# A change to a kernel

A Trainium2 kernel in Tile for eight cores. Each change is traced through the code before it is run; then its result is given, and at the end why.

## The inputs

From the reference program:

~~~python
kernel_name = 'mk_adaln_d1_jaxref_r8_2581e8'
~~~

The reference program's inputs, by name, type and shape, before any split over the cores:

~~~text
L0_attn_x: bfloat16 [16, 512, 128]
L0_attn_Wq: bfloat16 [128, 128]
L0_attn_bq: bfloat16 [128]
L0_attn_Wk: bfloat16 [128, 128]
L0_attn_bk: bfloat16 [128]
L0_attn_Wv: bfloat16 [128, 128]
L0_attn_bv: bfloat16 [128]
L0_attn_Wo: bfloat16 [128, 128]
L0_attn_bo: bfloat16 [128]
L0_attn_ln_g: bfloat16 [128]
L0_attn_ln_b: bfloat16 [128]
L0_ffn_router_w: bfloat16 [128, 8]
L0_ffn_w_in: bfloat16 [8, 128, 128]
L0_ffn_b_in: bfloat16 [8, 128]
L0_ffn_w_out: bfloat16 [8, 128, 128]
L0_ffn_b_out: bfloat16 [8, 128]
L0_c: bfloat16 [16, 128]
L0_wmod: bfloat16 [128, 768]
~~~

## The kernel

This version passes the check below.

~~~python
import concourse.bass as bass
import concourse.tile as tile
from concourse import mybir
from concourse.libnrt import (
    PhysicalAddress,
    get_dma_mask_from_physical,
    logical_to_physical_core_id,
)
F32 = mybir.dt.float32
BF16 = mybir.dt.bfloat16
ACT = mybir.ActivationFunctionType
ALU = mybir.AluOpType
AX = mybir.AxisListType
ENG = mybir.EngineType
N_CORES = 8
S = 2
P = 128
J = 4
JH = 2
C = 128
H = 16
D = 8
E = 8
T = J * P
EPS = 1e-5
def input_shard_spec():
    mesh = ("core_a", "core_b", "hbm")
    return {"L0_attn_x": (mesh, None, None), "L0_c": (mesh, None)}
def kernel(tc, ins, outs):
    nc = tc.nc
    out = outs[0]
    pe, act, dve, pool_e, sp = nc.tensor, nc.scalar, nc.vector, nc.gpsimd, nc.sync
    with (
        tc.tile_pool(name="sb", bufs=1) as sb,
        tc.tile_pool(name="work", bufs=2) as wk,
        tc.tile_pool(name="hbuf", bufs=4) as hb,
        tc.psum_pool(name="ps", bufs=1) as ps,
    ):
        def bank(s, i, name, shape=(P, 512), dt=F32):
            return ps.tile(list(shape), dt, name=name, tag=f"bank{s}{i}")
        act.preload_act_table_set("natural_log_exp_and_others")
        x_sb = sb.tile([P, S, J, C], BF16, name="x_sb")
        wnat = sb.tile([P, 4, C], BF16, name="wnat")
        colb = sb.tile([P, 16], BF16, name="colb")
        cT = sb.tile([P, S], BF16, name="cT")
        wmod = sb.tile([P, 6 * C], BF16, name="wmod")
        rw = sb.tile([P, E], BF16, name="rw")
        w_in = sb.tile([P, E, C], BF16, name="w_in")
        w_out = sb.tile([P, E, C], BF16, name="w_out")
        b_out = sb.tile([E, C], BF16, name="b_out")
        land = sb.tile([P, N_CORES, S, J, C], BF16, name="land")
        x_in = ins["L0_attn_x"]
        def col(n):
            return ins[n].rearrange("(c o) -> c o", o=1)
        act.dma_start(out=cT[:], in_=ins["L0_c"].rearrange("s c -> c s"))
        sp.dma_start(out=x_sb[:, 0], in_=x_in[0].rearrange("(p j) c -> p j c", j=J))
        act.dma_start(out=wmod[:], in_=ins["L0_wmod"][:, :])
        sp.dma_start(out=wnat[:, 0, :], in_=ins["L0_attn_Wk"][:, :])
        sp.dma_start(out=wnat[:, 1, :], in_=ins["L0_attn_Wq"][:, :])
        sp.dma_start(out=x_sb[:, 1], in_=x_in[1].rearrange("(p j) c -> p j c", j=J))
        sp.dma_start(out=wnat[:, 2, :], in_=ins["L0_attn_Wv"][:, :])
        sp.dma_start(out=colb[:, 12:13], in_=col("L0_attn_bq"))
        sp.dma_start(out=colb[:, 13:14], in_=col("L0_attn_bv"))
        sp.dma_start(out=wnat[:, 3, :], in_=ins["L0_attn_Wo"][:, :])
        sp.dma_start(out=colb[:, 10:11], in_=col("L0_attn_ln_g"))
        sp.dma_start(out=colb[:, 11:12], in_=col("L0_attn_ln_b"))
        sp.dma_start(out=colb[:, 14:15], in_=col("L0_attn_bo"))
        sp.dma_start(out=w_out[:], in_=ins["L0_ffn_w_out"].rearrange("e h d -> h e d"))
        sp.dma_start(out=w_in[:], in_=ins["L0_ffn_w_in"].rearrange("e d h -> d e h"))
        sp.dma_start(out=rw[:], in_=ins["L0_ffn_router_w"][:, :])
        sp.dma_start(out=colb[:, 0:8], in_=ins["L0_ffn_b_in"].rearrange("e h -> h e"))
        sp.dma_start(out=b_out[:], in_=ins["L0_ffn_b_out"][:, :])
        ci = sb.tile([P, 2, P], BF16, name="ci")
        cmat, ident = ci[:, 0, :], ci[:, 1, :]
        eps = sb.tile([P, 1], F32, name="eps")
        inv_c = sb.tile([P, P], BF16, name="inv_c")
        headones = sb.tile([P, H], BF16, name="headones")
        spread = sb.tile([P, J, H, D], BF16, name="spread")
        dve.memset(ident, 1.0)
        dve.memset(eps[:], EPS)
        dve.memset(headones[:], 1.0)
        dve.memset(spread[:], 1.0)
        dve.memset(inv_c[:], 1.0 / C)
        nqm, gates, vs = [], [], []
        for s in range(S):
            nqm.append(sb.tile([P, P], BF16, name=f"nqm{s}"))
            dve.memset(nqm[s][:, J * H :], 0.0)
            vs.append(sb.tile([P, J, C + 1], BF16, name=f"v{s}"))
            dve.memset(vs[s][:, :, C : C + 1], 1.0)
        inv_blk = sb.tile([P, J, P], BF16, name="inv_blk")
        dve.memset(inv_blk[:], 0.0)
        for j in range(J):
            dve.memset(inv_blk[:, j, 32 * j : 32 * j + 32], 1.0 / C)
        hsel = sb.tile([P, J, 2, J, H], BF16, name="hsel")
        dve.memset(hsel[:], 0.0)
        zeros = sb.tile([P, P], BF16, name="zeros")
        dve.memset(zeros[:], 0.0)
        for s in range(S):
            gates.append(sb.tile([P, J, P], BF16, name=f"gates{s}"))
            dve.memset(gates[s][:], 0.0)
        bo_s = sb.tile([P, S, C], BF16, name="bo_s")
        dve.memset(bo_s[:], 0.0)
        pool_e.affine_select(out=ident, in_=ident, pattern=[[-1, P]], compare_op=ALU.is_equal,
                             fill=0.0, base=0, channel_multiplier=1)
        pool_e.affine_select(out=headones[:], in_=headones[:], pattern=[[-D, H]], compare_op=ALU.is_ge,
                             fill=0.0, base=0, channel_multiplier=1)
        pool_e.affine_select(out=headones[:], in_=headones[:], pattern=[[D, H]], compare_op=ALU.is_ge,
                             fill=0.0, base=D - 1, channel_multiplier=-1)
        ident4 = ident.unsqueeze(1).to_broadcast([P, J, P])
        xn = [sb.tile([P, J, C], BF16, name=f"xn{s}") for s in range(S)]
        ln1 = [None] * S
        def stats1(s):
            st = wk.tile([P, J, 6], F32, name="st")
            mv = wk.tile([P, J, 2], F32, name="mv")
            rstd = wk.tile([P, J], F32, name="rstd")
            for j in range(J):
                dve.bn_stats(out=st[:, j, :], in_=x_sb[:, s, j, :])
            for j in range(J):
                dve.bn_aggr(out=mv[:, j, :], in_=st[:, j, :])
            act.activation(out=rstd[:], in_=mv[:, :, 1], func=ACT.Ln, bias=eps[:])
            act.activation(out=rstd[:], in_=rstd[:], func=ACT.Exp, scale=-0.5)
            ln1[s] = (mv, rstd)
        def norm1(s, j, eng):
            mv, rstd = ln1[s]
            eng.tensor_scalar(out=xn[s][:, j, :], in0=x_sb[:, s, j, :], scalar1=mv[:, j, 0:1],
                              scalar2=rstd[:, j : j + 1], op0=ALU.subtract, op1=ALU.mult)
        stats1(0)
        cm = sb.tile([P, S], F32, name="cm")
        dve.tensor_scalar(out=cm[:], in0=cT[:], scalar1=-80.0, scalar2=None, op0=ALU.max)
        act.activation(out=cm[:], in_=cm[:], func=ACT.Exp, scale=-1.0)
        dve.tensor_scalar(out=cm[:], in0=cm[:], scalar1=1.0, scalar2=None, op0=ALU.add)
        dve.reciprocal(out=cm[:], in_=cm[:])
        sil = sb.tile([P, S], F32, name="sil")
        dve.tensor_tensor(out=sil[:], in0=cm[:], in1=cT[:], op=ALU.mult)
        sc = sb.tile([P, 2, S], BF16, name="sc")
        dve.tensor_copy(out=sc[:, 0, :], in_=sil[:])
        dve.tensor_tensor(out=sc[:, 1, :], in0=sil[:], in1=sc[:, 0, :], op=ALU.subtract)
        mod_ps = bank(1, 3, "mod_ps", (P, 5, S))
        for blk in range(5):
            for part in range(2):
                pe.matmul(mod_ps[:, blk, :], lhsT=wmod[:, blk * C : (blk + 1) * C], rhs=sc[:, part, :],
                          start=part == 0, stop=part == 1)
        modc = sb.tile([P, 5, S], F32, name="modc")
        dve.tensor_copy(out=modc[:], in_=mod_ps[:])
        dve.tensor_scalar(out=modc[:, 1::3, :], in0=modc[:, 1::3, :], scalar1=1.0, scalar2=None, op0=ALU.add)
        sa_c, ca_c, ga_c, sb_c, cb_c = (modc[:, i, :] for i in range(5))
        for j in range(J):
            norm1(0, j, pool_e if j == 3 else dve)
        wT_ps = bank(1, 2, "wT_ps", (P, 4, C), BF16)
        for i in range(3):
            pe.transpose(wT_ps[:, i, :], wnat[:, i, :], ident)
        wT = sb.tile([P, 4, C], BF16, name="wT")
        act.copy(out=wT[:, 0:3, :], in_=wT_ps[:, 0:3, :])
        WK, WQ, WV, WO = (wT[:, i, :] for i in range(4))
        cols = sb.tile([P, 16], F32, name="cols")
        dve.tensor_copy(out=cols[:, 10:15], in_=colb[:, 10:15])
        g_c, lb_c, bq_c = cols[:, 10:11], cols[:, 11:12], cols[:, 12:13]
        stats1(1)
        for j in range(J):
            norm1(1, j, pool_e if j >= 2 else dve)
        pool_e.affine_select(out=spread[:], in_=spread[:], pattern=[[-H, J], [-1, H], [0, D]],
                             compare_op=ALU.is_equal, fill=0.0, base=0, channel_multiplier=1)
        mask = sb.tile([P, H, D], BF16, name="mask")
        pool_e.tensor_copy(out=mask[:], in_=headones[:].unsqueeze(2).to_broadcast([P, H, D]))
        maskf = mask[:].rearrange("p h d -> p (h d)")
        for j in range(J):
            pool_e.tensor_copy(out=hsel[:, j, :, j, :], in_=headones[:].unsqueeze(1).to_broadcast([P, 2, H]))
        pool_e.tensor_tensor(out=cmat, in0=ident, in1=inv_c[:], op=ALU.subtract)
        bv_ps = bank(1, 1, "bv_ps", (P, C))
        pe.matmul(bv_ps[:], lhsT=colb[:, 13:14].to_broadcast([P, P]), rhs=ident, start=True, stop=True)
        bvm = sb.tile([P, C], F32, name="bvm")
        dve.tensor_tensor(out=bvm[:], in0=maskf, in1=bv_ps[:], op=ALU.mult)
        prep = {}
        def prep_wo():
            gt = sb.tile([P, S], F32, name="gt")
            dve.scalar_tensor_tensor(out=gt[:], in0=ga_c, scalar=-1.0, in1=ga_c, op0=ALU.mult, op1=ALU.max)
            gs = sb.tile([P, S], F32, name="gs")
            dve.tensor_scalar(out=gs[:], in0=ga_c, scalar1=0.0, scalar2=2.0, op0=ALU.is_ge, op1=ALU.mult)
            dve.tensor_scalar(out=gt[:], in0=gt[:], scalar1=0.25, scalar2=None, op0=ALU.max)
            gac = sb.tile([P, S], F32, name="gac")
            dve.scalar_tensor_tensor(out=gac[:], in0=gs[:], scalar=-1.0, in1=gt[:], op0=ALU.add, op1=ALU.mult)
            prep["gac"] = gac
            wog = sb.tile([P, S, C], BF16, name="wog")
            wo2 = sb.tile([P, S, 2, C], BF16, name="wo2")
            rhsM = sb.tile([P, S, 3, C], BF16, name="rhsM")
            wo2_ps = bank(1, 0, "wo2_ps", (P, S, 2, C))
            for s in range(S):
                pool_e.tensor_scalar(out=wog[:, s, :], in0=wnat[:, 3, :], scalar1=gac[:, s : s + 1], scalar2=None,
                                     op0=ALU.mult)
                pool_e.tensor_copy(out=rhsM[:, s, 0, :], in_=cmat)
                pe.matmul(wo2_ps[:, s].rearrange("p a c -> p (a c)"), lhsT=wog[:, s, :],
                          rhs=ci[:].rearrange("p a c -> p (a c)"), start=True, stop=True)
            act.activation(out=wo2[:], in_=wo2_ps[:], func=ACT.Copy, scale=g_c)
            wo3_ps = bank(1, 1, "wo3_ps", (P, S, 2, C))
            pe.matmul(wo3_ps[:].rearrange("p s a c -> p (s a c)"), lhsT=cmat,
                      rhs=wo2[:].rearrange("p s a c -> p (s a c)"), start=True, stop=True)
            act.copy(out=rhsM[:, :, 1:3, :], in_=wo3_ps[:])
            prep["rhsM"] = rhsM
        def prep_x():
            gac = prep["gac"]
            woT_ps = bank(1, 2, "woT_ps", (P, C), BF16)
            pe.transpose(woT_ps[:], wnat[:, 3, :], ident)
            act.copy(out=WO, in_=woT_ps[:])
            bp_ps = bank(1, 3, "bp_ps", (P, 1))
            pe.matmul(bp_ps[:], lhsT=WO, rhs=colb[:, 11:12], start=True, stop=True)
            bp = sb.tile([P, S], F32, name="bp")
            dve.scalar_tensor_tensor(out=bp[:], in0=cols[:, 14:15].to_broadcast([P, S]), scalar=bp_ps[:], in1=gac[:],
                                     op0=ALU.add, op1=ALU.mult)
            prep["bp"] = bp
            prep["xbT"] = sb.tile([P, S, J, P], BF16, name="xbT")
        def prep_xbT(s):
            xt_ps = bank(s, 3, "xt_ps", (P, J, P), BF16)
            for j in range(J):
                pe.transpose(xt_ps[:, j, :], x_sb[:, s, j, :], ident)
            act.activation(out=prep["xbT"][:, s], in_=xt_ps[:], func=ACT.Identity, bias=prep["bp"][:, s : s + 1])
        def prep_ffn():
            gb_ps = bank(1, 1, "gb_ps", (P, S, C))
            for s in range(S):
                for part in range(2):
                    pe.matmul(gb_ps[:, s, :], lhsT=sc[:, part, s : s + 1].to_broadcast([P, P]),
                              rhs=wmod[:, 5 * C :], start=part == 0, stop=part == 1)
            sgn = sb.tile([P, S, C], F32, name="sgn")
            dve.tensor_scalar(out=sgn[:], in0=gb_ps[:], scalar1=0.0, scalar2=0.5, op0=ALU.is_ge, op1=ALU.subtract)
            grow = sb.tile([P, S, C], F32, name="grow")
            act.activation(out=grow[:], in_=gb_ps[:], func=ACT.Abs, scale=2.0)
            dve.scalar_tensor_tensor(out=grow[:], in0=grow[:], scalar=0.5, in1=sgn[:], op0=ALU.max, op1=ALU.mult)
            wo_s = sb.tile([P, S, E, C], BF16, name="wo_s")
            for s in range(S):
                pool_e.tensor_tensor(out=wo_s[:, s], in0=w_out[:],
                                     in1=grow[:, s : s + 1, :].to_broadcast([P, E, C]), op=ALU.mult)
                pool_e.tensor_tensor(out=bo_s[0:E, s, :], in0=b_out[:], in1=grow[0:E, s, :], op=ALU.mult)
            prep["wo_s"] = wo_s
            sbb = sb.tile([P, S], BF16, name="sbb")
            dve.tensor_copy(out=sbb[:], in_=sb_c)
            bi_ps = bank(1, 2, "bi_ps", (P, E, S))
            for e in range(E):
                pe.matmul(bi_ps[:, e, :], lhsT=w_in[:, e, :], rhs=sbb[:], start=True, stop=True)
            b_in_s = sb.tile([P, E, S], F32, name="b_in_s")
            dve.tensor_tensor(out=b_in_s[:], in0=bi_ps[:], in1=colb[:, 0:8].unsqueeze(2).to_broadcast([P, E, S]), op=ALU.add)
            prep["sbb"], prep["b_in_s"] = sbb, b_in_s
        eqr = [sb.tile([P, J, P], BF16, name=f"eqr{s}") for s in range(S)]
        mst = [sb.tile([P, 3, C], BF16, name=f"mst{s}") for s in range(S)]
        h2T = [sb.tile([P, J, P], BF16, name=f"h2T{s}") for s in range(S)]
        gT = [sb.tile([P, J, P], BF16, name=f"gT{s}") for s in range(S)]
        g_sb = [sb.tile([P, E, T], BF16, name=f"g_sb{s}") for s in range(S)]
        y_sb = [[sb.tile([P, JH, C], BF16, name=f"y{s}_{h}") for h in range(2)] for s in range(S)]
        n_ps_gates = [3, 0]
        lasts = [None] * S
        def flat(ap):
            return ap.rearrange("p j t -> p (j t)")
        def rstd_rows(s, cen_ps, i_var, i_r):
            sq = wk.tile([P, J, P], BF16, name="sq")
            act.activation(out=flat(sq[:]), in_=cen_ps[:], func=ACT.Square)
            var_ps = bank(s, i_var, "var_ps", (P, P))
            for j in range(J):
                pe.matmul(var_ps[:], lhsT=inv_blk[:, j, :], rhs=sq[:, j, :], start=j == 0, stop=j == J - 1)
            yield
            lv = wk.tile([P, P], F32, name="lv")
            act.activation(out=lv[:], in_=var_ps[:], func=ACT.Ln, bias=eps[:])
            r = wk.tile([P, P], BF16, name="r")
            act.activation(out=r[:], in_=lv[:], func=ACT.Exp, scale=-0.5)
            r_ps = bank(s, i_r, "r_ps", (P, J, P))
            for j in range(J):
                pe.matmul(r_ps[:, j, :], lhsT=ident[:, 32 * j : 32 * j + 1].to_broadcast([P, P]), rhs=r[:],
                          start=True, stop=True)
            yield r_ps
        def chain(s):
            t_ps = bank(s, 0, "t_ps", (P, J, P), BF16)
            for j in range(J):
                pe.transpose(t_ps[:, j, :], xn[s][:, j, :], ident)
            hT = wk.tile([P, J, P], BF16, name="hT")
            act.activation(out=hT[:], in_=t_ps[:], func=ACT.Identity, bias=sa_c[:, s : s + 1], scale=ca_c[:, s : s + 1])
            yield
            q_ps = bank(s, 2, "q_ps")
            pe.matmul(q_ps[:], lhsT=colb[:, 12:13].to_broadcast([P, P]), rhs=ident4, start=True, stop=False)
            kT_ps = bank(s, 1, "kT_ps")
            pe.matmul(kT_ps[:], lhsT=WK, rhs=hT[:], start=True, stop=True)
            for j in range(J):
                pe.matmul(q_ps[:, j * C : (j + 1) * C], lhsT=hT[:, j, :], rhs=WQ, start=False, stop=j == J - 1)
            nkm = wk.tile([P, 1], BF16, name="nkm")
            dve.tensor_reduce(out=nkm[:], in_=kT_ps[:], axis=AX.X, op=ALU.max, negate=True)
            dve.tensor_reduce(out=nqm[s][:, 0 : J * H], in_=q_ps[:].rearrange("p (g d) -> p g d", d=D), axis=AX.X,
                              op=ALU.max, negate=True)
            v_ps = bank(s, 3, "v_ps")
            for j in range(J):
                pe.matmul(v_ps[:, j * C : (j + 1) * C], lhsT=hT[:, j, :], rhs=WV, start=True, stop=True)
            act.copy(out=vs[s][:, :, 0:C], in_=v_ps[:].rearrange("p (j c) -> p j c", j=J))
            yield
            k_ps = bank(s, 0, "k_ps")
            pe.matmul(k_ps[:], lhsT=zeros[:], rhs=ident4, start=True, stop=False)
            for j in range(J):
                pe.matmul(k_ps[:, j * C : (j + 1) * C], lhsT=hT[:, j, :], rhs=WK, start=False, stop=False)
            pe.matmul(k_ps[:], lhsT=nkm[:].to_broadcast([P, P]), rhs=ident4, start=False, stop=True)
            ek = wk.tile([P, J, C], BF16, name="ek")
            act.activation(out=ek[:], in_=k_ps[:], func=ACT.Exp)
            qT_ps = bank(s, 1, "qT_ps")
            pe.matmul(qT_ps[:], lhsT=WQ, rhs=hT[:], start=True, stop=False)
            nqT_ps = bank(s, 2, "nqT_ps", (P, P), BF16)
            pe.transpose(nqT_ps[:], nqm[s][:], ident)
            nqT = wk.tile([P, P], BF16, name="nqT")
            dve.tensor_copy(out=nqT[:], in_=nqT_ps[:])
            for j in range(J):
                pe.matmul(qT_ps[:, j * P : (j + 1) * P], lhsT=spread[:, j].rearrange("k h d -> k (h d)"), rhs=nqT[:],
                          start=False, stop=j == J - 1)
            yield
            eqT = wk.tile([P, J, P], BF16, name="eqT")
            act.activation(out=eqT[:], in_=qT_ps[:], func=ACT.Exp, bias=bq_c)
            st_ps = bank(s, 3, "st_ps", (P, C + 1))
            for j in range(J):
                pe.matmul(st_ps[:], lhsT=ek[:, j, :], rhs=vs[s][:, j, :], start=j == 0, stop=j == J - 1)
            rk = wk.tile([P, 1], F32, name="rk")
            dve.reciprocal(out=rk[:], in_=st_ps[:, C : C + 1])
            stt = wk.tile([P, C], F32, name="stt")
            dve.scalar_tensor_tensor(out=stt[:], in0=st_ps[:, 0:C], scalar=rk[:], in1=maskf, op0=ALU.mult, op1=ALU.mult)
            state = wk.tile([P, C], BF16, name="state")
            dve.tensor_tensor(out=state[:], in0=stt[:], in1=bvm[:], op=ALU.add)
            yield
            den_ps = bank(s, 2, "den_ps", (P, P))
            for j in range(J):
                pe.matmul(den_ps[:], lhsT=hsel[:, j].rearrange("p a j h -> p (a j h)"), rhs=eqT[:, j, :],
                          start=j == 0, stop=j == J - 1)
            ld = wk.tile([P, P], F32, name="ld")
            act.activation(out=ld[:], in_=den_ps[:], func=ACT.Ln)
            rd = wk.tile([P, P], BF16, name="rd")
            act.activation(out=rd[:], in_=ld[:], func=ACT.Exp, scale=-1.0)
            sT_ps = bank(s, 3, "sT_ps", (P, C), BF16)
            pe.transpose(sT_ps[:], state[:], ident)
            sT = wk.tile([P, C], BF16, name="sT")
            dve.tensor_copy(out=sT[:], in_=sT_ps[:])
            yield
            rd_ps = bank(s, 0, "rd_ps", (P, J, P))
            for j in range(J):
                pe.matmul(rd_ps[:, j, :], lhsT=spread[:, j].rearrange("k h d -> k (h d)"), rhs=rd[:], start=True, stop=True)
            m_ps = bank(s, 1, "m_ps", (P, 3 * C))
            pe.matmul(m_ps[:], lhsT=sT[:], rhs=prep["rhsM"][:, s].rearrange("p a c -> p (a c)"), start=True, stop=True)
            act.copy(out=mst[s][:].rearrange("p a c -> p (a c)"), in_=m_ps[:])
            eqn = wk.tile([P, J, P], BF16, name="eqn")
            dve.tensor_tensor(out=eqn[:], in0=eqT[:], in1=rd_ps[:], op=ALU.mult)
            yield
            oc_ps = bank(s, 2, "oc_ps")
            pe.matmul(oc_ps[:], lhsT=mst[s][:, 0, :], rhs=eqn[:], start=True, stop=True)
            for r_ps in rstd_rows(s, oc_ps, 3, 0):
                yield
            dve.tensor_tensor(out=eqr[s][:], in0=eqn[:], in1=r_ps[:], op=ALU.mult)
            xc_ps = bank(s, 1, "xc_ps")
            pe.matmul(xc_ps[:], lhsT=cmat, rhs=prep["xbT"][:, s], start=True, stop=False)
            pe.matmul(xc_ps[:], lhsT=mst[s][:, 1, :], rhs=eqr[s][:], start=False, stop=True)
            yield
            first = True
            for r_ps in rstd_rows(s, xc_ps, 3, 0):
                if first:
                    xc = wk.tile([P, J, P], BF16, name="xc")
                    act.activation(out=flat(xc[:]), in_=xc_ps[:], func=ACT.Copy, scale=cb_c[:, s : s + 1])
                    first = False
                yield
            dve.tensor_tensor(out=h2T[s][:], in0=xc[:], in1=r_ps[:], op=ALU.mult)
            l_ps = bank(s, 2, "l_ps", (P, J, E))
            pe.matmul(l_ps[:], lhsT=prep["sbb"][:, s : s + 1].to_broadcast([P, P]),
                      rhs=rw[:].unsqueeze(1).to_broadcast([P, J, E]), start=True, stop=False)
            for j in range(J):
                pe.matmul(l_ps[:, j, :], lhsT=h2T[s][:, j, :], rhs=rw[:], start=False, stop=j == J - 1)
            yield
            top = wk.tile([P, J, 8], F32, name="top")
            for j in range(J):
                dve.max(out=top[:, j, :], in_=l_ps[:, j, :])
            d = wk.tile([P, J, E], F32, name="d")
            dve.tensor_tensor(out=d[:], in0=l_ps[:], in1=top[:, :, 0:1].to_broadcast([P, J, E]), op=ALU.subtract)
            ex = wk.tile([P, J, E], F32, name="ex")
            lasts[s] = act.activation(out=ex[:], in_=d[:], func=ACT.Exp)
            sel = wk.tile([P, J, E], F32, name="sel")
            dve.tensor_tensor(out=sel[:], in0=l_ps[:], in1=top[:, :, 1:2].to_broadcast([P, J, E]), op=ALU.is_ge)
            yield
            sm = wk.tile([P, J], F32, name="sm")
            dve.tensor_reduce(out=sm[:], in_=ex[:], axis=AX.X, op=ALU.add)
            dve.tensor_tensor(out=sel[:], in0=sel[:], in1=ex[:], op=ALU.mult)
            rs = wk.tile([P, J], F32, name="rs")
            dve.reciprocal(out=rs[:], in_=sm[:])
            dve.tensor_tensor(out=gates[s][:, :, 0:E], in0=sel[:], in1=rs[:].unsqueeze(2).to_broadcast([P, J, E]),
                              op=ALU.mult)
            gT_ps = bank(s, 2, "gT_ps", (P, J, P), BF16)
            for j in range(J):
                pe.transpose(gT_ps[:, j, :], gates[s][:, j, :], ident)
            dve.tensor_copy(out=gT[s][:], in_=gT_ps[:])
            for e in range(n_ps_gates[s], E):
                sp.dma_start(out=g_sb[s][:, e, :], in_=flat(gT[s][e : e + 1]).unsqueeze(1).to_broadcast([1, P, T]))
            yield
        gelus = []
        def moe(s):
            xbT, wo_s, b_in_s = prep["xbT"], prep["wo_s"], prep["b_in_s"]
            y_ps = bank(s, 3, "y_ps", (P, J, C))
            pe.matmul(y_ps[:], lhsT=zeros[:], rhs=ident4, start=True, stop=False)
            for j in range(J):
                pe.matmul(y_ps[:, j, :], lhsT=xbT[:, s, j, :], rhs=ident, start=False, stop=False)
                pe.matmul(y_ps[:, j, :], lhsT=eqr[s][:, j, :], rhs=mst[s][:, 2, :], start=False, stop=False)
                pe.matmul(y_ps[:, j, :], lhsT=gT[s][:, j, :], rhs=bo_s[:, s, :], start=False, stop=False)
            hs = {}
            def hidden(e):
                if e < E:
                    h_ps = bank(s, e % 2, "h_ps")
                    pe.matmul(h_ps[:], lhsT=w_in[:, e, :], rhs=h2T[s][:], start=True, stop=True)
                    hs[e] = h_ps
            hidden(0)
            hidden(1)
            for e in range(E):
                h = hb.tile([P, J, P], BF16, name="h")
                ge = act.activation(out=flat(h[:]), in_=hs[e][:], func=ACT.Gelu_apprx_tanh, bias=b_in_s[:, e, s : s + 1])
                gelus.append(ge)
                hg = hb.tile([P, J, P], BF16, name="hg")
                if e < n_ps_gates[s]:
                    g_ps = bank(s, 2, "g_ps")
                    pe.matmul(g_ps[:], lhsT=ident[:, e : e + 1].to_broadcast([P, P]), rhs=gT[s][:], start=True, stop=True)
                    dve.tensor_tensor(out=flat(hg[:]), in0=flat(h[:]), in1=g_ps[:], op=ALU.mult)
                else:
                    dve.tensor_tensor(out=flat(hg[:]), in0=flat(h[:]), in1=g_sb[s][:, e, :], op=ALU.mult)
                hidden(e + 2)
                for j in range(J):
                    pe.matmul(y_ps[:, j, :], lhsT=hg[:, j, :], rhs=wo_s[:, s, e, :], start=False,
                              stop=e == E - 1 and j == J - 1)
                yield
            act.copy(out=y_sb[s][0][:], in_=y_ps[:, 0:JH, :])
            dve.tensor_copy(out=y_sb[s][1][:], in_=y_ps[:, JH:, :])
            yield
        extra = {1: prep_wo, 3: prep_x, 4: lambda: prep_xbT(0), 5: prep_ffn, 6: lambda: prep_xbT(1)}
        chains = [chain(0), chain(1)]
        live = [True, True]
        k = 0
        while any(live):
            for s in range(S):
                if live[s] and k >= s:
                    live[s] = next(chains[s], "end") != "end"
                if s == 0 and k in extra:
                    extra[k]()
            k += 1
        for s in range(S):
            for _ in moe(s):
                pass
        for ge in gelus:
            tc.add_manual_dep(ge.ins, lasts[-1].ins.name,
                              mybir.DependencyInfo(mybir.DependencyClass.NoSync, mybir.DependencyReason.DATA),
                              reason="one table switch")
        dst = out.rearrange("(r s) (p h j) c -> s h p r j c", s=S, h=2, j=JH)
        pieces = [(s, h) for s in range(S) for h in range(2)]
        with tc.collective(replica_groups=[list(range(N_CORES))], shared_outs=[land[:]], sems=len(pieces)) as cc:
            for arm in tc.SwitchCoreId([ENG.Pool, ENG.SP], n=128):
                me = arm.logical % N_CORES
                if me == 0:
                    cc.wait_entry_barrier(synchronizes=[])
                    for i, (s, h) in enumerate(pieces):
                        total = 0
                        for r in range(1, N_CORES):
                            src_phys = logical_to_physical_core_id(arm.logical + r)
                            total += bin(get_dma_mask_from_physical(src_phys, arm.pa.phys)).count("1")
                        sp.dma_start(out=dst[s, h][:, 0], in_=y_sb[s][h][:])
                        zone = land[:, 1:, s, h * JH : (h + 1) * JH, :]
                        cc.wait_inc(cc.sems[i], total, acquire=[zone])
                        sp.dma_start(out=dst[s, h][:, 1:], in_=zone)
                else:
                    root = PhysicalAddress.from_phys(logical_to_physical_core_id(arm.logical - me))
                    mask_e = get_dma_mask_from_physical(arm.pa.phys, root.phys)
                    for i, (s, h) in enumerate(pieces):
                        cc.remote_dma(land[:, me, s, h * JH : (h + 1) * JH, :], y_sb[s][h][:],
                                      remote_sem=cc.sems[i], pid=root.pnc, routing_id=root.rid,
                                      dma_engine_mask=mask_e)
~~~

## The check

Each version is built for the chip and then run in the instruction-level simulator with its race detector on. The run must end, and the outputs must be finite and agree with the reference within bounds. A version can fail by a data race, a semaphore race, a deadlock, NaN or inf, wrong values, a read of memory that it has not written, or a refusal by the build. The simulator fills memory that was never written with NaN and refuses most reads of bytes that still belong to an earlier tile. Tile gives a tile its slot at its first write; tiles of one tag take their slots in the order in which the code first writes them, while other ready work may be reordered; a deadlock over slots is found when the kernel is built. The race detector takes semaphore waits and drains, with what follows from them, as order. Queue order serves between TensorE's matmuls and transposes, except in the row-tile case below; on another engine it does not order a compute instruction's write after an earlier compute instruction's read, whatever the distance. It also counts as data races, when nothing orders them, two engines on one PSUM bank and 32-partition quadrant, reads included; two matmuls from different row tiles of one tiling mode into one bank and quadrant; and two Pool instructions in which different Q7 cores both read or both write the same 16 partitions, the cores being counted from each operand's start partition. A wait on an engine's compute instruction covers its earlier compute instructions. Most reads of SBUF or PSUM bytes last written under another tensor's name are refused, padding included.

## Change 1, to the kernel above

~~~diff
--- before.py
+++ after.py
@@ -52,34 +52,37 @@
         x_in = ins["L0_attn_x"]
         def col(n):
             return ins[n].rearrange("(c o) -> c o", o=1)
+        sp.dma_start(out=x_sb[:, 0], in_=x_in[0].rearrange("(p j) c -> p j c", j=J))
         act.dma_start(out=cT[:], in_=ins["L0_c"].rearrange("s c -> c s"))
-        sp.dma_start(out=x_sb[:, 0], in_=x_in[0].rearrange("(p j) c -> p j c", j=J))
         act.dma_start(out=wmod[:], in_=ins["L0_wmod"][:, :])
         sp.dma_start(out=wnat[:, 0, :], in_=ins["L0_attn_Wk"][:, :])
         sp.dma_start(out=wnat[:, 1, :], in_=ins["L0_attn_Wq"][:, :])
+        sp.dma_start(out=colb[:, 12:13], in_=col("L0_attn_bq"))
+        sp.dma_start(out=wnat[:, 2, :], in_=ins["L0_attn_Wv"][:, :])
         sp.dma_start(out=x_sb[:, 1], in_=x_in[1].rearrange("(p j) c -> p j c", j=J))
-        sp.dma_start(out=wnat[:, 2, :], in_=ins["L0_attn_Wv"][:, :])
-        sp.dma_start(out=colb[:, 12:13], in_=col("L0_attn_bq"))
+        sp.dma_start(out=wnat[:, 3, :], in_=ins["L0_attn_Wo"][:, :])
         sp.dma_start(out=colb[:, 13:14], in_=col("L0_attn_bv"))
-        sp.dma_start(out=wnat[:, 3, :], in_=ins["L0_attn_Wo"][:, :])
         sp.dma_start(out=colb[:, 10:11], in_=col("L0_attn_ln_g"))
+        sp.dma_start(out=w_out[:], in_=ins["L0_ffn_w_out"].rearrange("e h d -> h e d"))
         sp.dma_start(out=colb[:, 11:12], in_=col("L0_attn_ln_b"))
         sp.dma_start(out=colb[:, 14:15], in_=col("L0_attn_bo"))
-        sp.dma_start(out=w_out[:], in_=ins["L0_ffn_w_out"].rearrange("e h d -> h e d"))
+        sp.dma_start(out=b_out[:], in_=ins["L0_ffn_b_out"][:, :])
         sp.dma_start(out=w_in[:], in_=ins["L0_ffn_w_in"].rearrange("e d h -> d e h"))
         sp.dma_start(out=rw[:], in_=ins["L0_ffn_router_w"][:, :])
         sp.dma_start(out=colb[:, 0:8], in_=ins["L0_ffn_b_in"].rearrange("e h -> h e"))
-        sp.dma_start(out=b_out[:], in_=ins["L0_ffn_b_out"][:, :])
         ci = sb.tile([P, 2, P], BF16, name="ci")
         cmat, ident = ci[:, 0, :], ci[:, 1, :]
         eps = sb.tile([P, 1], F32, name="eps")
         inv_c = sb.tile([P, P], BF16, name="inv_c")
+        ones = sb.tile([P, S], BF16, name="ones")
         headones = sb.tile([P, H], BF16, name="headones")
         spread = sb.tile([P, J, H, D], BF16, name="spread")
+        zeros = sb.tile([P, T], BF16, name="zeros")
+        dve.memset(zeros[:], 0.0)
         dve.memset(ident, 1.0)
         dve.memset(eps[:], EPS)
+        dve.memset(ones[:], 1.0)
         dve.memset(headones[:], 1.0)
-        dve.memset(spread[:], 1.0)
         dve.memset(inv_c[:], 1.0 / C)
         nqm, gates, vs = [], [], []
         for s in range(S):
@@ -87,14 +90,8 @@
             dve.memset(nqm[s][:, J * H :], 0.0)
             vs.append(sb.tile([P, J, C + 1], BF16, name=f"v{s}"))
             dve.memset(vs[s][:, :, C : C + 1], 1.0)
-        inv_blk = sb.tile([P, J, P], BF16, name="inv_blk")
-        dve.memset(inv_blk[:], 0.0)
-        for j in range(J):
-            dve.memset(inv_blk[:, j, 32 * j : 32 * j + 32], 1.0 / C)
         hsel = sb.tile([P, J, 2, J, H], BF16, name="hsel")
         dve.memset(hsel[:], 0.0)
-        zeros = sb.tile([P, P], BF16, name="zeros")
-        dve.memset(zeros[:], 0.0)
         for s in range(S):
             gates.append(sb.tile([P, J, P], BF16, name=f"gates{s}"))
             dve.memset(gates[s][:], 0.0)
@@ -102,10 +99,14 @@
         dve.memset(bo_s[:], 0.0)
         pool_e.affine_select(out=ident, in_=ident, pattern=[[-1, P]], compare_op=ALU.is_equal,
                              fill=0.0, base=0, channel_multiplier=1)
+        pool_e.memset(spread[:], 1.0)
         pool_e.affine_select(out=headones[:], in_=headones[:], pattern=[[-D, H]], compare_op=ALU.is_ge,
                              fill=0.0, base=0, channel_multiplier=1)
         pool_e.affine_select(out=headones[:], in_=headones[:], pattern=[[D, H]], compare_op=ALU.is_ge,
                              fill=0.0, base=D - 1, channel_multiplier=-1)
+        warm_ps = bank(0, 3, "warm_ps")
+        for _ in range(10):
+            pe.matmul(warm_ps[:], lhsT=zeros[:, 0:P], rhs=zeros[:], start=True, stop=True)
         ident4 = ident.unsqueeze(1).to_broadcast([P, J, P])
         xn = [sb.tile([P, J, C], BF16, name=f"xn{s}") for s in range(S)]
         ln1 = [None] * S
@@ -128,28 +129,29 @@
         cm = sb.tile([P, S], F32, name="cm")
         dve.tensor_scalar(out=cm[:], in0=cT[:], scalar1=-80.0, scalar2=None, op0=ALU.max)
         act.activation(out=cm[:], in_=cm[:], func=ACT.Exp, scale=-1.0)
-        dve.tensor_scalar(out=cm[:], in0=cm[:], scalar1=1.0, scalar2=None, op0=ALU.add)
-        dve.reciprocal(out=cm[:], in_=cm[:])
+        act.activation(out=cm[:], in_=cm[:], func=ACT.Ln, bias=1.0)
+        act.activation(out=cm[:], in_=cm[:], func=ACT.Exp, scale=-1.0)
         sil = sb.tile([P, S], F32, name="sil")
+        sc = sb.tile([P, 2, S], BF16, name="sc")
+        dve.tensor_tensor(out=sc[:, 0, :], in0=cm[:], in1=cT[:], op=ALU.mult)
         dve.tensor_tensor(out=sil[:], in0=cm[:], in1=cT[:], op=ALU.mult)
-        sc = sb.tile([P, 2, S], BF16, name="sc")
-        dve.tensor_copy(out=sc[:, 0, :], in_=sil[:])
         dve.tensor_tensor(out=sc[:, 1, :], in0=sil[:], in1=sc[:, 0, :], op=ALU.subtract)
+        for j in range(J):
+            norm1(0, j, pool_e if j == 3 else dve)
         mod_ps = bank(1, 3, "mod_ps", (P, 5, S))
         for blk in range(5):
             for part in range(2):
                 pe.matmul(mod_ps[:, blk, :], lhsT=wmod[:, blk * C : (blk + 1) * C], rhs=sc[:, part, :],
-                          start=part == 0, stop=part == 1)
+                          start=part == 0, stop=part == 1 and blk % 3 != 1)
+            if blk % 3 == 1:
+                pe.matmul(mod_ps[:, blk, :], lhsT=ident, rhs=ones[:], start=False, stop=True)
         modc = sb.tile([P, 5, S], F32, name="modc")
         dve.tensor_copy(out=modc[:], in_=mod_ps[:])
-        dve.tensor_scalar(out=modc[:, 1::3, :], in0=modc[:, 1::3, :], scalar1=1.0, scalar2=None, op0=ALU.add)
         sa_c, ca_c, ga_c, sb_c, cb_c = (modc[:, i, :] for i in range(5))
-        for j in range(J):
-            norm1(0, j, pool_e if j == 3 else dve)
         wT_ps = bank(1, 2, "wT_ps", (P, 4, C), BF16)
+        wT = sb.tile([P, 4, C], BF16, name="wT")
         for i in range(3):
             pe.transpose(wT_ps[:, i, :], wnat[:, i, :], ident)
-        wT = sb.tile([P, 4, C], BF16, name="wT")
         act.copy(out=wT[:, 0:3, :], in_=wT_ps[:, 0:3, :])
         WK, WQ, WV, WO = (wT[:, i, :] for i in range(4))
         cols = sb.tile([P, 16], F32, name="cols")
@@ -244,25 +246,26 @@
         gT = [sb.tile([P, J, P], BF16, name=f"gT{s}") for s in range(S)]
         g_sb = [sb.tile([P, E, T], BF16, name=f"g_sb{s}") for s in range(S)]
         y_sb = [[sb.tile([P, JH, C], BF16, name=f"y{s}_{h}") for h in range(2)] for s in range(S)]
-        n_ps_gates = [3, 0]
+        n_ps_gates = [2, 0]
+        gate_dmas = [((2, 4), (4, 8)), ((0, 4), (4, 8))]
         lasts = [None] * S
+        gelus = []
         def flat(ap):
             return ap.rearrange("p j t -> p (j t)")
         def rstd_rows(s, cen_ps, i_var, i_r):
             sq = wk.tile([P, J, P], BF16, name="sq")
             act.activation(out=flat(sq[:]), in_=cen_ps[:], func=ACT.Square)
-            var_ps = bank(s, i_var, "var_ps", (P, P))
-            for j in range(J):
-                pe.matmul(var_ps[:], lhsT=inv_blk[:, j, :], rhs=sq[:, j, :], start=j == 0, stop=j == J - 1)
-            yield
-            lv = wk.tile([P, P], F32, name="lv")
-            act.activation(out=lv[:], in_=var_ps[:], func=ACT.Ln, bias=eps[:])
-            r = wk.tile([P, P], BF16, name="r")
-            act.activation(out=r[:], in_=lv[:], func=ACT.Exp, scale=-0.5)
+            var_ps = bank(s, i_var, "var_ps", (P, J))
+            for j in range(J):
+                pe.matmul(var_ps[:, j : j + 1], lhsT=sq[:, j, :], rhs=inv_c[:, 0:1], start=True, stop=True)
+            yield
+            ve = wk.tile([P, J], F32, name="ve")
+            dve.tensor_scalar(out=ve[:], in0=var_ps[:], scalar1=EPS, scalar2=None, op0=ALU.add)
+            r = wk.tile([P, J], BF16, name="r")
+            pool_e.tensor_scalar(out=r[:], in0=ve[:], scalar1=-0.5, scalar2=None, op0=ALU.pow)
             r_ps = bank(s, i_r, "r_ps", (P, J, P))
             for j in range(J):
-                pe.matmul(r_ps[:, j, :], lhsT=ident[:, 32 * j : 32 * j + 1].to_broadcast([P, P]), rhs=r[:],
-                          start=True, stop=True)
+                pe.matmul(r_ps[:, j, :], lhsT=r[:, j : j + 1].to_broadcast([P, P]), rhs=ident, start=True, stop=True)
             yield r_ps
         def chain(s):
             t_ps = bank(s, 0, "t_ps", (P, J, P), BF16)
@@ -287,7 +290,7 @@
             act.copy(out=vs[s][:, :, 0:C], in_=v_ps[:].rearrange("p (j c) -> p j c", j=J))
             yield
             k_ps = bank(s, 0, "k_ps")
-            pe.matmul(k_ps[:], lhsT=zeros[:], rhs=ident4, start=True, stop=False)
+            pe.matmul(k_ps[:], lhsT=zeros[:, 0:P], rhs=zeros[:], start=True, stop=False)
             for j in range(J):
                 pe.matmul(k_ps[:, j * C : (j + 1) * C], lhsT=hT[:, j, :], rhs=WK, start=False, stop=False)
             pe.matmul(k_ps[:], lhsT=nkm[:].to_broadcast([P, P]), rhs=ident4, start=False, stop=True)
@@ -322,7 +325,7 @@
             ld = wk.tile([P, P], F32, name="ld")
             act.activation(out=ld[:], in_=den_ps[:], func=ACT.Ln)
             rd = wk.tile([P, P], BF16, name="rd")
-            act.activation(out=rd[:], in_=ld[:], func=ACT.Exp, scale=-1.0)
+            lasts[s] = act.activation(out=rd[:], in_=ld[:], func=ACT.Exp, scale=-1.0)
             sT_ps = bank(s, 3, "sT_ps", (P, C), BF16)
             pe.transpose(sT_ps[:], state[:], ident)
             sT = wk.tile([P, C], BF16, name="sT")
@@ -365,11 +368,15 @@
                 dve.max(out=top[:, j, :], in_=l_ps[:, j, :])
             d = wk.tile([P, J, E], F32, name="d")
             dve.tensor_tensor(out=d[:], in0=l_ps[:], in1=top[:, :, 0:1].to_broadcast([P, J, E]), op=ALU.subtract)
-            ex = wk.tile([P, J, E], F32, name="ex")
-            lasts[s] = act.activation(out=ex[:], in_=d[:], func=ACT.Exp)
+            th = wk.tile([P, J, E], F32, name="th")
+            gelus.append(act.activation(out=th[:], in_=d[:], func=ACT.Tanh, scale=0.5))
             sel = wk.tile([P, J, E], F32, name="sel")
             dve.tensor_tensor(out=sel[:], in0=l_ps[:], in1=top[:, :, 1:2].to_broadcast([P, J, E]), op=ALU.is_ge)
             yield
+            ex = wk.tile([P, J, E], F32, name="ex")
+            dve.tensor_scalar(out=ex[:], in0=th[:], scalar1=-1.0, scalar2=1.0, op0=ALU.mult, op1=ALU.add)
+            dve.reciprocal(out=ex[:], in_=ex[:])
+            dve.scalar_tensor_tensor(out=ex[:], in0=th[:], scalar=1.0, in1=ex[:], op0=ALU.add, op1=ALU.mult)
             sm = wk.tile([P, J], F32, name="sm")
             dve.tensor_reduce(out=sm[:], in_=ex[:], axis=AX.X, op=ALU.add)
             dve.tensor_tensor(out=sel[:], in0=sel[:], in1=ex[:], op=ALU.mult)
@@ -381,26 +388,35 @@
             for j in range(J):
                 pe.transpose(gT_ps[:, j, :], gates[s][:, j, :], ident)
             dve.tensor_copy(out=gT[s][:], in_=gT_ps[:])
-            for e in range(n_ps_gates[s], E):
-                sp.dma_start(out=g_sb[s][:, e, :], in_=flat(gT[s][e : e + 1]).unsqueeze(1).to_broadcast([1, P, T]))
-            yield
-        gelus = []
+            for e0, e1 in gate_dmas[s]:
+                sp.dma_start(out=g_sb[s][:, e0:e1, :].rearrange("p e t -> e p t"),
+                             in_=flat(gT[s][e0:e1]).unsqueeze(1).to_broadcast([e1 - e0, P, T]))
+            yield
         def moe(s):
             xbT, wo_s, b_in_s = prep["xbT"], prep["wo_s"], prep["b_in_s"]
-            y_ps = bank(s, 3, "y_ps", (P, J, C))
-            pe.matmul(y_ps[:], lhsT=zeros[:], rhs=ident4, start=True, stop=False)
-            for j in range(J):
-                pe.matmul(y_ps[:, j, :], lhsT=xbT[:, s, j, :], rhs=ident, start=False, stop=False)
-                pe.matmul(y_ps[:, j, :], lhsT=eqr[s][:, j, :], rhs=mst[s][:, 2, :], start=False, stop=False)
-                pe.matmul(y_ps[:, j, :], lhsT=gT[s][:, j, :], rhs=bo_s[:, s, :], start=False, stop=False)
+            if s == S - 1:
+                halves = [bank(s, 3, "ya_ps", (P, JH, C)), bank(s, 2, "yb_ps", (P, JH, C))]
+            else:
+                y_ps = bank(s, 3, "y_ps", (P, J, C))
+                halves = [y_ps[:, 0:JH, :], y_ps[:, JH:, :]]
+            def y_of(j):
+                return halves[j // JH][:, j % JH, :]
+            for y in halves if s == S - 1 else [y_ps]:
+                n = y.shape[1] * C
+                pe.matmul(y[:], lhsT=zeros[:, 0:P], rhs=zeros[:, 0:n], start=True, stop=False)
+            for j in range(J):
+                pe.matmul(y_of(j), lhsT=xbT[:, s, j, :], rhs=ident, start=False, stop=False)
+                pe.matmul(y_of(j), lhsT=eqr[s][:, j, :], rhs=mst[s][:, 2, :], start=False, stop=False)
+                pe.matmul(y_of(j), lhsT=gT[s][:, j, :], rhs=bo_s[:, s, :], start=False, stop=False)
             hs = {}
             def hidden(e):
                 if e < E:
-                    h_ps = bank(s, e % 2, "h_ps")
+                    h_ps = bank(*h_banks[s][e % len(h_banks[s])], "h_ps")
                     pe.matmul(h_ps[:], lhsT=w_in[:, e, :], rhs=h2T[s][:], start=True, stop=True)
                     hs[e] = h_ps
-            hidden(0)
-            hidden(1)
+            ahead = len(h_banks[s])
+            for e in range(ahead):
+                hidden(e)
             for e in range(E):
                 h = hb.tile([P, J, P], BF16, name="h")
                 ge = act.activation(out=flat(h[:]), in_=hs[e][:], func=ACT.Gelu_apprx_tanh, bias=b_in_s[:, e, s : s + 1])
@@ -412,33 +428,36 @@
                     dve.tensor_tensor(out=flat(hg[:]), in0=flat(h[:]), in1=g_ps[:], op=ALU.mult)
                 else:
                     dve.tensor_tensor(out=flat(hg[:]), in0=flat(h[:]), in1=g_sb[s][:, e, :], op=ALU.mult)
-                hidden(e + 2)
+                hidden(e + ahead)
                 for j in range(J):
-                    pe.matmul(y_ps[:, j, :], lhsT=hg[:, j, :], rhs=wo_s[:, s, e, :], start=False,
-                              stop=e == E - 1 and j == J - 1)
+                    last = j == J - 1 or (s == S - 1 and j == JH - 1)
+                    pe.matmul(y_of(j), lhsT=hg[:, j, :], rhs=wo_s[:, s, e, :], start=False, stop=e == E - 1 and last)
                 yield
-            act.copy(out=y_sb[s][0][:], in_=y_ps[:, 0:JH, :])
-            dve.tensor_copy(out=y_sb[s][1][:], in_=y_ps[:, JH:, :])
-            yield
-        extra = {1: prep_wo, 3: prep_x, 4: lambda: prep_xbT(0), 5: prep_ffn, 6: lambda: prep_xbT(1)}
-        chains = [chain(0), chain(1)]
-        live = [True, True]
-        k = 0
-        while any(live):
-            for s in range(S):
-                if live[s] and k >= s:
-                    live[s] = next(chains[s], "end") != "end"
-                if s == 0 and k in extra:
-                    extra[k]()
-            k += 1
+            act.copy(out=y_sb[s][0][:], in_=halves[0][:])
+            dve.tensor_copy(out=y_sb[s][1][:], in_=halves[1][:])
+            for h in range(2):
+                (act if s == S - 1 else sp).dma_start(out=dst[s, h][:, 0], in_=y_sb[s][h][:])
+            yield
+        h_banks = [[(0, 0), (0, 1)], [(1, 0), (1, 1), (0, 0), (0, 1)]]
+        dst = out.rearrange("(r s) (p h j) c -> s h p r j c", s=S, h=2, j=JH)
+        extra = {0: prep_ffn, 1: prep_wo, 3: prep_x, 4: lambda: prep_xbT(0), 6: lambda: prep_xbT(1)}
+        for k, _ in enumerate(chain(0)):
+            if k in extra:
+                extra[k]()
+        for _ in chain(1):
+            pass
+        switch = act.preload_act_table_set("gelu_apprx_tanh_and_others")
         for s in range(S):
             for _ in moe(s):
                 pass
-        for ge in gelus:
-            tc.add_manual_dep(ge.ins, lasts[-1].ins.name,
+        def follow(later, earlier):
+            tc.add_manual_dep(later.ins, earlier.ins.name,
                               mybir.DependencyInfo(mybir.DependencyClass.NoSync, mybir.DependencyReason.DATA),
                               reason="one table switch")
-        dst = out.rearrange("(r s) (p h j) c -> s h p r j c", s=S, h=2, j=JH)
+        for last in lasts:
+            follow(switch, last)
+        for ge in gelus:
+            follow(ge, switch)
         pieces = [(s, h) for s in range(S) for h in range(2)]
         with tc.collective(replica_groups=[list(range(N_CORES))], shared_outs=[land[:]], sems=len(pieces)) as cc:
             for arm in tc.SwitchCoreId([ENG.Pool, ENG.SP], n=128):
@@ -450,7 +469,6 @@
                         for r in range(1, N_CORES):
                             src_phys = logical_to_physical_core_id(arm.logical + r)
                             total += bin(get_dma_mask_from_physical(src_phys, arm.pa.phys)).count("1")
-                        sp.dma_start(out=dst[s, h][:, 0], in_=y_sb[s][h][:])
                         zone = land[:, 1:, s, h * JH : (h + 1) * JH, :]
                         cc.wait_inc(cc.sems[i], total, acquire=[zone])
                         sp.dma_start(out=dst[s, h][:, 1:], in_=zone)
~~~

### Trace

1. The diff, in order.
   - Loads: the same transfers and destinations in another order on SP and ACT.
   - Constants: `zeros` grows to [P, 512], `ones` [P, S] is new, `inv_blk` goes, and the `spread` memset moves to Pool.
   - Warm-up: ten matmuls write `warm_ps`, bank (0,3).
   - Modulation: sigmoid by Ln/Exp, and the +1 by a third matmul into `mod_ps`, bank (1,3).
   - `rstd_rows`: `var_ps` becomes [P, J], with a DVE add, a Pool `pow`, and `r` as [P, J].
   - `chain`: `lasts[s]` moves to the `rd` Exp, Tanh replaces Exp for the gates, and gate DMAs are grouped over e.
   - `moe`: two y banks for s=1, four h banks for s=1, own-row stores on every core.
   - Driver: chain(0) runs whole, then chain(1); `prep_ffn` moves to k=0. A table switch gets manual edges. The root's own store leaves the arm.

2. Loads and constants. Each `colb` column range still has one writer: 0:8, 10, 11, 12, 13 and 14. All five reads of `zeros` follow its memset; a use `zeros[:, 0:P]` with `rhs=zeros[:]` gives N=512, one bank. `pool_e.memset(spread[:], 1.0)` precedes Pool's affine_select on it; both start at partition 0, so each Q7 core meets only its own 16 partitions. Nothing reads `inv_blk` any more, since its only reader was the replaced `var_ps` matmul.

3. Is `warm_ps` a slot trap? It is the first tile of bank (0,3), is never read, and releases after its tenth matmul. The next tile of that tag is chain(0)'s `v_ps`. No instruction of the warm-up waits on anything but the `zeros` memset. It closes.

4. Modulation. For blk=0: part 0 starts, part 1 adds and stops. For blk=1 (1 % 3 == 1): start, add, then `lhsT=ident, rhs=ones` adds 1 to each value with stop. Blk 4 is the same, so `ca` and `cb` get the +1, matching `modc[:, 1::3, :]`. Each start clears bits over the bank, but the groups are closed one by one and data is kept, as the Trainium skill states under PSUM. The sigmoid: exp(-ln(1+exp(-c))) equals 1/(1+exp(-c)); with c at least -80 the exponential stays about 5.5e34, finite. `sc[:, 0]` rounds the same product as before.

5. Variance. `sq[:, j, :]` is [channel, token] and `inv_c[:, 0:1]` is 1/C, so `var_ps[:, j]` holds the variance of token p in group j. Then `lhsT=r[:, j : j + 1].to_broadcast([P, P])` with `rhs=ident` gives r[n, j] at every row m, column n, which is what the multiply by `r_ps` needs. Pool reads `ve` and writes `r`, both in SBUF, so Pool has no PSUM operand. ve is at least EPS, so the power is finite. `inv_c` is bf16 and 1/128 is exact.

6. Gates. With th = tanh(d/2) and d at most 0, (1+th)/(1-th) equals exp(d). 1-th lies in 1 to 2, so the reciprocal is finite; the top entry gives exactly 1. The sum is at least 1.

7. Can the manual edges form a cycle? `gelus` now holds the two Tanh instructions, emitted before `switch`. Tanh of chain 0 must follow `switch`, which must follow `lasts[1]`, chain 1's `rd`. Does chain 1 up to `rd` need anything released after chain 0's Tanh? Its work tags to that point (hT, nkm, ek, nqT, eqT, rk, stt, state, ld, rd) have one tile per chain, and `bufs=2` gives the second its own slot. `sq`, `ve` and `r` come twice per chain, but chain 1 first writes them after `rd`, and chain 0's copies are read before its Tanh. Chain 1's PSUM tags are (1,0) to (1,3). The tiles just before them are from `prep_*`, none of which reads Tanh output. After `rd` no Exp or Ln remains in either chain, so `lasts` does not come back through the switch. The graph closes without a cycle.

8. Preparation order. k=0: `prep_ffn` uses (1,1) after `bvm` read `bv_ps`, and (1,2) after the `wT_ps` copy. k=1: `prep_wo` uses (1,0), then (1,1) after `gb_ps` is read by `sgn` and `grow`. Chain section 5 needs `rhsM`, made at k=1. k=3: `prep_x` on (1,2), (1,3). k=4: `xt_ps` on (0,3) after `sT_ps` is copied out, and before `var_ps`. Chain 0 first reads `xbT[:, 0]` three sections later. k=6: `xbT[:, 1]`, before chain(1) starts. `sbb` exists from k=0.

9. moe. s=0: one `y_ps`, zeroed with n = 512; stop only at e=7, j=3. s=1: ya in (1,3), yb in (1,2), each zeroed with n = 256, and stop at j=1 and j=3 of e=7. `n_ps_gates[1]` is 0, so no `g_ps` takes (1,2). h banks: s=0 e=0,1 use (0,0),(0,1), and `hidden(2)` comes after gelu 0 read bank (0,0). s=1 e=0..3 use four banks, and `hidden(4)` follows gelu 0. The last trips, e+4 above 7, do nothing. Gates: s=0 reads `g_sb` for e=2..7, covered by (2,4) and (4,8); s=1 reads 0..7, covered by (0,4) and (4,8).

10. Gate DMA form. `g_sb[s][:, e0:e1, :].rearrange("p e t -> e p t")` puts e first and the partition second: for (4,8), dims of 4 (step 512 elements), 128 (one row each), 512. The source runs 4 partitions, 128 repeats, 512 elements, so element orders agree and the intended copy is right. Is the destination legal? The Trainium skill's DMA rules say that an SBUF-side pattern stepping partitions in a later dim mis-addresses on the chip, and that neuron-cc rejects the plain transposed form. Whether the DMA builder puts the partition dim first when it lowers the pair is not printed. This stays open: a refusal or wrong gates if the dims are lowered as written, correct if they are reordered or walked flat.

11. Stores. `dst[s, h][:, 0]` is [P, JH, C], as `y_sb[s][h]` is. The root later writes `[:, 1:]`, other rows. Other cores now write their own `out`, whose rows they did not write before; the shared memory named in the collective is only `land`. The sems and totals are unchanged: four pieces, four sems.

12. Weighing. Arithmetic, banks, slots and edges all close. The riskiest ordering is Tanh before `switch` in the text, closed by `bufs=2` and the separate banks of chain 1. The one open place is the transposed destination of step 10; the element mapping there is right, and only an unseen lowering would break it. The forecast is a pass, with refusal by the build as the main alternative.

Verdict before the run: it passes the check (chance of passing: 57 in 100).

### Result

The version was refused by the build.

~~~text
AssertionError: tensor_scalar on nc.gpsimd: op0=pow and op1=bypass must each be one of bypass, add, subtract, mult, max, min, is_equal, is_gt, is_ge, is_le, is_lt, the Pool engine's TENSOR_SCALAR op set (neuron-cc: NCC_IXCG966 "Instruction engine check failed (Pool)"; a bit-vector op pair is a Vector-engine-only form there, NCC_IBIR766). not_equal and the bit-vector ops run on nc.vector.tensor_scalar; divide, pow, mod and abs_max on neither engine's tensor_scalar
~~~

## Trying a fix

The build refuses a `tensor_scalar` on `nc.gpsimd` with `op0=pow` and `op1=bypass`: `pow` is outside the Pool op set, and the message adds that neither engine's `tensor_scalar` takes it. Change 1 brought it in with `pool_e.tensor_scalar(out=r[:], in0=ve[:], scalar1=-0.5, scalar2=None, op0=ALU.pow)` in `rstd_rows`, replacing ScalarE Ln and Exp. It is the only printed `pow`. Step 5 checked the memory and the range, not the op. Moving it to DVE would not help. A repair has to form (var+EPS)^-0.5 from legal operations while keeping the [P, J] layout. Ln with bias `eps` and Exp with scale -0.5 do so within the table set already loaded. Because `switch` follows `lasts`, set at the earlier `rd` Exp, `lasts[s]` has to move to this later Exp, or `switch` could precede it.

~~~diff
--- before.py
+++ after.py
@@ -260,8 +260,8 @@
                 pe.matmul(var_ps[:, j : j + 1], lhsT=sq[:, j, :], rhs=inv_c[:, 0:1], start=True, stop=True)
             yield
-            ve = wk.tile([P, J], F32, name="ve")
-            dve.tensor_scalar(out=ve[:], in0=var_ps[:], scalar1=EPS, scalar2=None, op0=ALU.add)
+            lv = wk.tile([P, J], F32, name="lv")
+            act.activation(out=lv[:], in_=var_ps[:], func=ACT.Ln, bias=eps[:])
             r = wk.tile([P, J], BF16, name="r")
-            pool_e.tensor_scalar(out=r[:], in0=ve[:], scalar1=-0.5, scalar2=None, op0=ALU.pow)
+            lasts[s] = act.activation(out=r[:], in_=lv[:], func=ACT.Exp, scale=-0.5)
             r_ps = bank(s, i_r, "r_ps", (P, J, P))
             for j in range(J):
@@ -326,5 +326,5 @@
             act.activation(out=ld[:], in_=den_ps[:], func=ACT.Ln)
             rd = wk.tile([P, P], BF16, name="rd")
-            lasts[s] = act.activation(out=rd[:], in_=ld[:], func=ACT.Exp, scale=-1.0)
+            act.activation(out=rd[:], in_=ld[:], func=ACT.Exp, scale=-1.0)
             sT_ps = bank(s, 3, "sT_ps", (P, C), BF16)
             pe.transpose(sT_ps[:], state[:], ident)
~~~

No `pow` remains, and Ln then Exp gives the same reciprocal root. The later `lasts[1]` still needs nothing after chain 0's Tanh: `sq`, `lv` and `r` are consumed before that Tanh, and chain 1 keeps its own PSUM banks. So no cycle is expected. The refusal may have hidden a fault in the gate DMA with its partition dimension second, or in the table preload edge; these carry most of the remaining risk. Chance of passing: 66 in 100.

The patched version was refused by the build.

~~~text
ValueError: I-496: neuron-cc cannot compile the DMA traced at kernel.py:392. Its destination access pattern on g_sb0_268 is [[512, 2], [4096, 128], [1, 512]] ([step, count] in elements, after Bass reshaped it to match the other side), starting at element 1024. Dim 0 has a step of 512, but dim 0 on SB visits partitions, which are 4096 elements apart in this tensor. To stay inside one partition, make that partition dim 0 with a count of 1 and put the steps in later dims, for example tile[p : p + 1, :].rearrange("o (a b) -> o a b", b=...). To visit several partitions, step a multiple of 4096 elements, or issue one DMA for each step of dim 0.
~~~

### A second try, on top of the first

The first try cured its fault: the `pow` refusal is gone, and a fault it hid now shows. The message cites the first gate DMA, e0:e1 of 2:4 into `g_sb0`: its destination is [[512, 2], [4096, 128], [1, 512]] from element 1024, which is 2·T. One partition holds E·T = 4096 elements, so dim 0 steps one expert, 512, while the 128 partitions stand second. Change 1's `.rearrange("p e t -> e p t")` sets this; all four grouped DMAs share it. As the Trainium skill's DMA page has it, partitions come from dim 0 alone. Step 10 left this open. Putting p first would move the source's partition step from dim 0 instead. One repair is to fix the expert within each DMA, so each group in `gate_dmas` issues one DMA per e.

~~~diff
--- before.py
+++ after.py
@@ -390,6 +390,7 @@
             dve.tensor_copy(out=gT[s][:], in_=gT_ps[:])
             for e0, e1 in gate_dmas[s]:
-                sp.dma_start(out=g_sb[s][:, e0:e1, :].rearrange("p e t -> e p t"),
-                             in_=flat(gT[s][e0:e1]).unsqueeze(1).to_broadcast([e1 - e0, P, T]))
+                for e in range(e0, e1):
+                    sp.dma_start(out=g_sb[s][:, e, :],
+                                 in_=flat(gT[s][e : e + 1]).unsqueeze(1).to_broadcast([1, P, T]))
             yield
         def moe(s):
~~~

Each destination now steps 4096 elements over 128 partitions in dim 0, and the source is one partition of `gT[s]` repeated, the form the passing kernel uses. The groups still cover experts 2 to 7 for s=0 and 0 to 7 for s=1, 14 DMAs against 13 before the change. The repair brings little risk of its own. A further fault could still lie in the preload edges, the immediate Ln bias or the early stores. Chance of passing: 77 in 100.

The patched version passed the check.

The run confirms that both refusals are gone and the whole passes in the simulator; the patched version was not run on a chip. It cures both faults. It gives up two parts of the change: the root is back on ScalarE as Ln and Exp, though on [P, J], and the gate DMAs are ungrouped, so `gate_dmas` now only gives ranges. The moved `lasts[s]` was not tested alone.

## Why change 1 failed

Two rules of the build decide the case. The first comes from its own message: a Pool `tensor_scalar` takes only listed ops, and `pow` is not among them. The kernel before the change used that form with subtract and mult (`norm1`, `wog`) and took the root with two activations.

The second is the partition rule that the second message states: on the SBUF side dim 0 visits the partitions, and the steps inside one partition belong in later dims. Before the change each gate DMA fixed one expert, so its destination `g_sb[s][:, e, :]` had the partitions first.

On a chip. The build refuses this version, so no program exists and nothing reaches a chip.

The trace in hindsight. Step 5 went wrong. It wrote "so Pool has no PSUM operand. ve is at least EPS, so the power is finite", testing memory and range but never whether Pool's tensor_scalar takes `ALU.pow`. The kernel before the change has `pow` nowhere; that made the op a new form needing its own check, though the op list itself is known only from the message.

Step 10 raised the right doubt about the gate destination and cited the rule, and the second refusal bore it out. The hope that the dims would be "reordered or walked flat" failed: the partition dim stayed second. Step 12 then called this "the one open place", although the pow op was open as well, and forecast a pass over a doubt that already had a stated rule behind it.

Steps 4, 6 and 8 hold, and so does step 9, whose ranges remain. Step 7 holds for the version it traced; its "After `rd` no Exp or Ln remains in either chain" is no longer true of the patched version, where `lasts[s]` is the last root Exp. Step 2's "All five reads of `zeros`" is a miscount: three matmul lines read it, each as both operands, and all follow the memset, so nothing turned on the number. Step 8's "three sections later" is four when counted in steps of `k`, since `rstd_rows` yields twice: `xbT[:, 0]` is made at k=4 and first read in the section that ends at k=8. The order it argues for is unchanged.

To carry over. When a change moves arithmetic to Pool with an ALU op that the kernel has not used there, check that op against the set allowed for that instruction on that engine, apart from memory and value range. When it rearranges the SBUF side of a DMA, check that dim 0 still carries the partitions; a correct element order does not make the pattern legal.
